# First-iteration reordering of the layer-norm statistics and bias-preparation steps on the Vector and GpSimd engines

A Trainium2 kernel in raw Bass, reviewed for correctness before it was run.

## The reference

~~~python
import numpy as np
import jax
import jax.numpy as jnp
def _softmax(x, axis=-1):
    return jax.nn.softmax(x, axis=axis)
def _gelu(x):
    return jax.nn.gelu(x, approximate=True)
def _silu(x):
    return jax.nn.silu(x)
def _sigmoid(x):
    return jax.nn.sigmoid(x)
def _layernorm(x, axis=-1, eps=1e-05):
    m = jnp.mean(x, axis=axis, keepdims=True)
    v = jnp.var(x, axis=axis, keepdims=True)
    return (x - m) / jnp.sqrt(v + eps)
def _scatter_add(tgt, idx, src, axis=0):
    return tgt.at[idx].add(src)
def _segment_sum(src, seg, n):
    return jax.ops.segment_sum(src, seg, n)
kernel_name = 'mk_xattn_seq_d2_seqx_r2_f2312b'
def setup_inputs(seed: int=0):
    np.random.seed(seed)
    _w = jnp.asarray
    def _rec_inputs():
        import jax
        import jax.numpy as jnp
        _rk = jax.random.key(seed)
        x = -0.000125 + 0.9999 * jax.random.normal(jax.random.fold_in(_rk, 1), (32, 256, 512), jnp.float32)
        _lenS = 256 - jax.random.randint(jax.random.fold_in(_rk, 7), (32,), 0, max(1, 256 // 4) + 1, jnp.int32)
        _lenS2 = 256 - jax.random.randint(jax.random.fold_in(_rk, 8), (32,), 0, max(1, 256 // 4) + 1, jnp.int32)
        _ctx_512P = jax.random.normal(jax.random.fold_in(_rk, 11), (32, 16, 256), jnp.float32)
        _ctx_512c = jax.random.dirichlet(jax.random.fold_in(_rk, 511), 0.3 * jnp.ones((16,), jnp.float32), (32, 256))
        _ctx_512t = jnp.einsum('bsk,bkd->bsd', _ctx_512c, _ctx_512P)
        _ctx_512t = _ctx_512t * jax.lax.rsqrt(jnp.mean(jnp.square(_ctx_512t)) + 1e-12) * 0.953939
        ctx_512 = 0.000227908 + 0.99994 * (_ctx_512t + 0.3 * jax.random.normal(jax.random.fold_in(_rk, 611), (32, 256, 256), jnp.float32))
        return (x, ctx_512)
    x, ctx_512 = _rec_inputs()
    def _L0_xattn_setup():
        import jax, jax.numpy as jnp
        import numpy as np
        B, T, E = (8, 2048, 512)
        M, L = (128, 256)
        EPS = 1e-06
        key = jax.random.key(seed)
        ks = jax.random.split(key, 5)
        return {'emb': jax.random.normal(ks[0], (B, T, E), dtype=jnp.float32), 'latent': jax.random.normal(ks[1], (B, M, L), dtype=jnp.float32), 'Wq': jax.random.normal(ks[2], (E, E), dtype=jnp.float32) * (1.0 / np.sqrt(E)), 'bq': jnp.zeros((E,), dtype=jnp.float32), 'Wk': jax.random.normal(ks[3], (L, E), dtype=jnp.float32) * (1.0 / np.sqrt(L)), 'bk': jnp.zeros((E,), dtype=jnp.float32), 'Wv': jax.random.normal(ks[4], (L, E), dtype=jnp.float32) * (1.0 / np.sqrt(L)), 'bv': jnp.zeros((E,), dtype=jnp.float32), 'gamma': jnp.ones((E,), dtype=jnp.float32), 'beta': jnp.zeros((E,), dtype=jnp.float32)}
    _L0_xattn_all = _L0_xattn_setup()
    _L0_xattn_in = {k: v for k, v in _L0_xattn_all.items() if k in ('Wq', 'bq', 'Wk', 'bk', 'Wv', 'bv', 'gamma', 'beta')}
    del _L0_xattn_all
    def _L1_xattn_setup():
        import jax, jax.numpy as jnp
        import numpy as np
        QUERY_DIM = 512
        KEY_DIM = 256
        HIDDEN_DIM = 512
        B, LQ, LK = (8, 1024, 1024)
        key = jax.random.key(seed)
        ks = jax.random.split(key, 10)
        s_q = 1.0 / np.sqrt(QUERY_DIM)
        s_k = 1.0 / np.sqrt(KEY_DIM)
        s_h = 1.0 / np.sqrt(HIDDEN_DIM)
        return {'query': jax.random.normal(ks[0], (B, LQ, QUERY_DIM), jnp.float32), 'key': jax.random.normal(ks[1], (B, LK, KEY_DIM), jnp.float32), 'Wq': jax.random.uniform(ks[2], (QUERY_DIM, HIDDEN_DIM), jnp.float32, -s_q, s_q), 'bq': jax.random.uniform(ks[3], (HIDDEN_DIM,), jnp.float32, -s_q, s_q), 'Wk': jax.random.uniform(ks[4], (KEY_DIM, HIDDEN_DIM), jnp.float32, -s_k, s_k), 'bk': jax.random.uniform(ks[5], (HIDDEN_DIM,), jnp.float32, -s_k, s_k), 'Wv': jax.random.uniform(ks[6], (KEY_DIM, HIDDEN_DIM), jnp.float32, -s_k, s_k), 'bv': jax.random.uniform(ks[7], (HIDDEN_DIM,), jnp.float32, -s_k, s_k), 'Wo': jax.random.uniform(ks[8], (HIDDEN_DIM, QUERY_DIM), jnp.float32, -s_h, s_h), 'bo': jax.random.uniform(ks[9], (QUERY_DIM,), jnp.float32, -s_h, s_h)}
    _L1_xattn_all = _L1_xattn_setup()
    _L1_xattn_in = {k: v for k, v in _L1_xattn_all.items() if k in ('Wq', 'bq', 'Wk', 'bk', 'Wv', 'bv', 'Wo', 'bo')}
    del _L1_xattn_all
    return {'x': x, 'ctx_512': ctx_512, 'L0_xattn_Wq': _L0_xattn_in['Wq'], 'L0_xattn_bq': _L0_xattn_in['bq'], 'L0_xattn_Wk': _L0_xattn_in['Wk'], 'L0_xattn_bk': _L0_xattn_in['bk'], 'L0_xattn_Wv': _L0_xattn_in['Wv'], 'L0_xattn_bv': _L0_xattn_in['bv'], 'L0_xattn_gamma': _L0_xattn_in['gamma'], 'L0_xattn_beta': _L0_xattn_in['beta'], 'L1_xattn_Wq': _L1_xattn_in['Wq'], 'L1_xattn_bq': _L1_xattn_in['bq'], 'L1_xattn_Wk': _L1_xattn_in['Wk'], 'L1_xattn_bk': _L1_xattn_in['bk'], 'L1_xattn_Wv': _L1_xattn_in['Wv'], 'L1_xattn_bv': _L1_xattn_in['bv'], 'L1_xattn_Wo': _L1_xattn_in['Wo'], 'L1_xattn_bo': _L1_xattn_in['bo']}
def reference(x, ctx_512, L0_xattn_Wq, L0_xattn_bq, L0_xattn_Wk, L0_xattn_bk, L0_xattn_Wv, L0_xattn_bv, L0_xattn_gamma, L0_xattn_beta, L1_xattn_Wq, L1_xattn_bq, L1_xattn_Wk, L1_xattn_bk, L1_xattn_Wv, L1_xattn_bv, L1_xattn_Wo, L1_xattn_bo):
    import jax
    import jax.numpy as jnp
    def _L0_xattn_ref(emb, latent, Wq, bq, Wk, bk, Wv, bv, gamma, beta):
        import jax, jax.numpy as jnp
        import numpy as np
        B, T, E = (8, 2048, 512)
        M, L = (128, 256)
        EPS = 1e-06
        q = jnp.einsum('bte,ef->btf', emb, Wq) + bq
        k = jnp.einsum('bml,le->bme', latent, Wk) + bk
        v = jnp.einsum('bml,le->bme', latent, Wv) + bv
        scale = 1.0 / jnp.sqrt(jnp.asarray(E, dtype=q.dtype))
        w = jnp.einsum('bte,bme->btm', q, k) * scale
        w = jax.nn.softmax(w, axis=1)
        pred = jnp.einsum('btm,bme->bte', w, v)
        x = pred + emb
        mu = jnp.mean(x, axis=-1, keepdims=True)
        var = jnp.var(x, axis=-1, keepdims=True)
        return (x - mu) * jax.lax.rsqrt(var + EPS) * gamma + beta
    def _L1_xattn_ref(query, key, Wq, bq, Wk, bk, Wv, bv, Wo, bo):
        import jax, jax.numpy as jnp
        import numpy as np
        QUERY_DIM = 512
        KEY_DIM = 256
        HIDDEN_DIM = 512
        B, LQ, LK = (8, 1024, 1024)
        scale = HIDDEN_DIM ** (-0.5)
        Q = jnp.einsum('bqd,dh->bqh', query, Wq) + bq
        K = jnp.einsum('bkd,dh->bkh', key, Wk) + bk
        V = jnp.einsum('bkd,dh->bkh', key, Wv) + bv
        scores = jnp.einsum('bqh,bkh->bqk', Q, K) * scale
        weights = jax.nn.softmax(scores, axis=-1)
        attended = jnp.einsum('bqk,bkh->bqh', weights, V)
        out = jnp.einsum('bqh,hd->bqd', attended, Wo) + bo
        return query + out
    x = _L0_xattn_ref(x, ctx_512, L0_xattn_Wq, L0_xattn_bq, L0_xattn_Wk, L0_xattn_bk, L0_xattn_Wv, L0_xattn_bv, L0_xattn_gamma, L0_xattn_beta)
    x = _L1_xattn_ref(x, ctx_512, L1_xattn_Wq, L1_xattn_bq, L1_xattn_Wk, L1_xattn_bk, L1_xattn_Wv, L1_xattn_bv, L1_xattn_Wo, L1_xattn_bo)
    return x
_drawn_inputs = setup_inputs
def setup_inputs(seed=0):
    import zlib
    import numpy as np
    out = dict(_drawn_inputs(seed))
    spreads = {'L0_xattn_bq': (0.0, 0.8),
     'L0_xattn_bk': (0.0, 0.1),
     'L0_xattn_bv': (0.0, 0.1),
     'L0_xattn_gamma': (1.0, 0.2),
     'L0_xattn_beta': (0.0, 0.1)}
    factors = {'L1_xattn_Wq': 2.779,
     'L1_xattn_bq': 8.0,
     'L1_xattn_Wk': 2.768,
     'L1_xattn_bk': 8.0,
     'L1_xattn_bv': 3.01}
    for name, (base, spread) in spreads.items():
        noise = np.random.default_rng([zlib.crc32(name.encode()), seed]).standard_normal(out[name].shape)
        drawn = base * np.exp(spread * noise) if base else spread * noise
        out[name] = jnp.asarray(drawn.astype(out[name].dtype))
    for name, factor in factors.items():
        out[name] = (out[name] * factor).astype(out[name].dtype)
    return out
~~~

## The kernel before

This version passed the check below.

Parts that the change does not touch are left out, as marked.

~~~python
from contextlib import ExitStack
import concourse.bass as bass
from concourse import mybir
F32 = mybir.dt.float32
F32R = mybir.dt.float32r
ALU = mybir.AluOpType
ACT = mybir.ActivationFunctionType
AX_X = mybir.AxisListType.X
P = 128
BANKS = 8
LOWEST = -3.4028235e38
EPS = 1e-6
FRONT = {"xT", "cT", "y", "s0", "rs", "wc", "pr"}
def tiles(name, n):
    return [(name, k) for k in range(n)]
STEADY = (tiles("xT", 4) + tiles("cT", 2) + tiles("y", 2) + tiles("nT", 4) + tiles("s0", 2)
          + tiles("y1", 2) + [("wc", 0), ("rs", 0), ("wc", 1)] + tiles("s1", 2) + tiles("pr", 2) + tiles("pt", 2)
          + [("pr", 2), ("pc", 0), ("pr", 3), ("pc", 1)] + tiles("out", 4))
PREP0 = [("wqT0", 0)] + tiles("wkT0", 2) + [("wqT0", 1), ("wqT0", 2), ("wqT0", 3)] + tiles("wqk0", 2)
PREP1A = tiles("wqT1", 4) + tiles("wkT1", 2) + tiles("wvT1", 2)
PREP1B = tiles("wqk1", 4)
PREP1C = [("wvo", 0), ("u1", 0), ("wvo", 1), ("c1", 0), ("bo1", 0)]
PREP_BANKS = (7, 3, 4, 0, 1, 2, 5, 6) + (0, 1, 2, 3, 4, 5) + (2, 3) + (6, 7, 2, 3) + (3, 1, 6, 0, 7)
def place_banks():
    bank, turn = {}, 0
    for t in STEADY:
        if t[0] == "rs":
            bank[t] = (turn + 4) % BANKS
        else:
            bank[t] = turn % BANKS
            turn += 1
# ... lines 32 to 34 left out
BANK = place_banks()
# ... lines 36 to 40 left out
FIRST = insert_after(front_only(STEADY), ("y", 1), tiles("u0", 1) + PREP1A)
FIRST = insert_after(FIRST, ("s0", 0), tiles("rb", 1))
FIRST = insert_after(FIRST, ("s0", 1), PREP1B)
FIRST = insert_after(FIRST, ("pr", 3), PREP1C)
FIRST = PREP0 + FIRST
LATE = (1, 2, 3)
BANK["late", 1], BANK["late", 2], BANK["late", 3] = 5, 0, 4
BEFORE_LAST = [t for t in STEADY if t[0] != "out" or t[1] not in LATE]
LAST = insert_after([t for t in STEADY if t[0] not in FRONT], ("nT", 3), [("late", 1)])
LAST = insert_after(LAST, ("y1", 1), [("late", 2)])
LAST = insert_after(LAST, ("pt", 0), [("late", 3)]) + [("end", 0)]
BANK["end", 0] = 0
class Iteration:
    def __init__(self, pairs, known, j=None):
        self.pairs, self.known, self.j = pairs, known, j
        self.front = j is not None or known < pairs
        self.back = j is not None or known > 0
        self.parity = known % 2
        self.before_last, self.last = j is None and known == pairs - 1, j is None and known == pairs
    def times(self, per, plus):
        return self.known * per + plus if self.j is None else self.j * (2 * per) + (self.known * per + plus)
    def loads(self):
        n = 16 * (self.known // 2 + 1)
        return n if self.j is None else self.j * 16 + n
    def next_loads(self):
        n = 16 * ((self.known + 1) // 2 + 1)
        return n if self.j is None else self.j * 16 + n
    @property
    def more(self):
# ... lines 70 to 81 left out
def two_cross_attentions(nc, x, ctx, wq0, bq0, wk0, bk0, wv0, bv0, gamma, beta,
                         wq1, bq1, wk1, bk1, wv1, bv1, wo1, bo1, out):
    S, T, D = x.shape
    M, C = ctx.shape[1:]
    PAIRS = S // 2
    KD, KC = D // P, C // P
    J = 2 * T // P
    RT, RM = T // P, M // P
    SCALE = float(D) ** -0.5
# ... lines 91 to 94 left out
    r0_rows = nc.dram_tensor("r0_rows", (J * P,), F32).ap()
    with ExitStack() as whole:
        def sb(name, shape, dt=F32, scope=whole):
            return scope.enter_context(nc.sbuf_tensor(name, shape, dt))
        def pair(name, shape, scope=whole):
            return sb(name + "_hi", shape, F32R, scope), sb(name + "_lo", shape, F32R, scope)
        def sem(name):
            return whole.enter_context(nc.semaphore(name))
        psum = [whole.enter_context(nc.psum_tensor(f"bank{b}", [P, 512], F32)) for b in range(BANKS)]
# ... lines 104 to 112 left out
        WQK = [pair("wqk0", [P, KD, C]), pair("wqk1", [P, KD, C])]
        WV0 = pair("wv0", [P, KC, D])
        WVO = pair("wvo", [P, KC, D])
# ... lines 116 to 119 left out
        XN = [sb("x_even", [P, J, D]), sb("x_odd", [P, J, D])]
# ... lines 121 to 123 left out
        XT = pair("xT", [P, KD, J * P])
        Y = pair("y", [P, KC, J * P])
        E0 = sb("e0", [P, 2, RM, T])
        N = sb("n", [P, J, D])
# ... lines 128 to 130 left out
        RB = sb("rb", [P, J * P])
# ... lines 132 to 139 left out
        W = pair("w", [P, 2, RM, T])
        WC = pair("wc", [P, 2, KC, T])
        CT, CN = [CT_even, CT_odd], [CN_even, CN_odd]
# ... lines 143 to 157 left out
        NT = pair("nT", [P, KD, J * P])
        Y1 = pair("y1", [P, KC, J * P])
        PT = pair("pt", [P, 2, RM, T])
        PC = pair("pc", [P, 2, KC, T])
        E1 = sb("e1", [P, 2, RT, M])
        R = sb("r", [P, J, D])
        r1s, negmx1, neg1, sum1, rinv1 = (sb(n, [P, J]) for n in ("r1s", "negmx1", "neg1", "sum1", "rinv1"))
        stats = sb("stats", [P, J, 6])
        mv = sb("mv", [P, J, 2])
        var_eps = sb("var_eps", [P, J])
        rstd, shift = sb("rstd", [P, J]), sb("shift", [P, RT])
        waited = sb("waited", [P, 2])
        minus_half = sb("minus_half", [P, J])
# ... lines 171 to 175 left out
        ROWS = 4
# ... lines 177 to 194 left out
        bias_ready, x_biased = sem("bias_ready"), sem("x_biased")
        stats_ready, mv_ready = sem("stats_ready"), sem("mv_ready")
        var_ready, rstd_ready, n_ready = sem("var_ready"), sem("rstd_ready"), sem("n_ready")
        shift_ready = sem("shift_ready")
# ... lines 199 to 211 left out
        def residual_of(it):
            return XN[1 - before_last.parity] if it.last else R
        def run(eng, iteration):
            iteration(Iteration(PAIRS, 0))
# ... lines 216 to 221 left out
        def _(sp):
# ... lines 223 to 260 left out
            def iteration(it):
                if it.more:
                    r0_made = known_early(it, it.times(1, 2))
                    r0_spread = known_early(it, it.times(16, 0)) if it.back else None
                    r0_in_rows = known_early(it, it.times(16, 16))
                    rb_free = known_early(it, it.times(J, J))
# ... lines 267 to 289 left out
                if it.last:
                    for j in range(J):
                        wait_emptied(sp, *((it, "late", j) if j in LATE else (before_last, "out", j)))
                    sp.dma_start(rows_of(out_rows, (PAIRS - 2) * J * P), R[:]).then_inc(rows_in_or_stored, 16)
                    for j in range(J - 1):
# ... lines 295 to 306 left out
        def _(pe):
# ... lines 308 to 339 left out
            def prepare0(it):
# ... lines 341 to 343 left out
                def product_of_block(k):
                    wait_emptied(pe, it, "wqT0", k)
                    g, h = divmod(k, 2)
                    dst = begin(it, "wqk0", g) if h == 0 else at(("wqk0", g))
                    terms = []
                    for e in range(KD):
# ... lines 350 to 464 left out
            def scores1(it):
                ct = CT[1 - it.parity]
                if it.last:
                    pe.wait_ge(hi["y1"], it.times(KC, 0))
                else:
                    for c in range(KC):
                        wait_emptied(pe, it, "y1", c)
                for b in range(2):
                    dst = begin(it, "s1", b)
                    for tt in range(RT):
                        t0 = b * T + tt * P
                        if it.last and (b, tt) == (0, 0):
# ... lines 477 to 508 left out
            def transpose_probs(it, b):
                wait_emptied(pe, it, "s1", b)
                transposes(it, "pt", b, [E1[:, b, tt, mt * P:(mt + 1) * P] for mt in range(RM) for tt in range(RT)])
            def apply(it, name, j, source, left, right):
                b, tt = divmod(j, RT)
                if tt == 0:
                    wait_emptied(pe, before_last if name == "late" else it, source, b)
                dst = begin(it, name, j)
                terms = []
# ... lines 518 to 520 left out
            def late_half(it, j, ct):
                b, tt = divmod(j, RT)
                dst = begin(it, "late", j) if ct == 0 else at(("late", j))
                mm = product(dst[:], passes([h[:, b, ct, tt * P:(tt + 1) * P] for h in PC],
                                            [h[:, ct, :] for h in WVO]), first=ct == 0, last=ct == KC - 1)
# ... lines 526 to 535 left out
            def last_output(it):
                j = J - 1
                b, tt = divmod(j, RT)
                for tile, cols in ((("out", j), slice(0, D // 2)), (("end", 0), slice(D // 2, D))):
                    dst = begin(it, *tile)
# ... lines 541 to 545 left out
            def iteration(it):
                begin_it = it.j is None and it.known == 0
                if begin_it:
                    prepare0(it)
                if it.front:
                    transpose_inputs(it)
                    project(it, "y", "xT", WQK[0], XT)
# ... lines 553 to 559 left out
                if begin_it:
                    scores0(it, (0,))
                    spread_first_r0(it)
                    scores0(it, (1,))
                elif it.front:
                    scores0(it)
                if begin_it:
# ... lines 567 to 569 left out
                if it.last:
                    wait_emptied(pe, before_last, "pc", 1)
                    late_half(it, 2, 0)
                if it.front:
                    weigh0(it, 0)
                    row_sums(it)
# ... lines 576 to 578 left out
                if it.last:
                    late_half(it, 2, 1)
                if it.front:
                    if begin_it:
                        pe.wait_ge(wv0_ready, 1)
# ... lines 584 to 593 left out
                for b in range(2):
                    if it.front and not it.before_last:
                        apply(it, "pr", 2 + b, "wc", WC, WV0)
                    if it.back:
# ... lines 598 to 601 left out
                if it.back:
                    if it.before_last:
                        first_output(it)
                    else:
                        for j in range(J - 1 if it.last else J):
                            apply(it, "out", j, "pc", PC, WVO)
                    if it.last:
# ... lines 609 to 613 left out
        def _(act):
            def round_bank(it, name, k, dst, bias=None):
                wait_filled(act, it, name, k)
                if bias is not None:
                    i = act.activation(dst, at((name, k))[:], ACT.Identity, bias=bias)
                else:
                    i = act.activation(dst, at((name, k))[:], ACT.Copy)
                i.then_inc(hi[name] if name in hi else prep_hi, 1)
            def copy_bank(it, name, k, dst):
                wait_filled(act, it, name, k)
# ... lines 624 to 626 left out
            def round_weights(it, L, k, scale):
                g, h = divmod(k, 2) if L == 0 else (k, 0)
                wait_filled(act, it, f"wqk{L}", g)
                act.activation(WQK[L][0][:, k, :], at((f"wqk{L}", g))[:, h * C:(h + 1) * C], ACT.Copy,
# ... lines 631 to 703 left out
            def softmax1(it):
                for b in range(2):
                    for tt in range(RT):
                        q = b * RT + tt
                        act.wait_ge(neg1_ready, it.times(J, q + 1 - J))
                        e = act.activation(E1[:, b, tt, :], at(("s1", b))[:, tt * M:(tt + 1) * M], ACT.Exp,
# ... lines 710 to 714 left out
            def normalise_first_rows(it):
                wait_filled(act, it, "nT", KD - 1)
                act.wait_ge(scaled_ready, it.times(J, 0))
                act.wait_ge(shift_ready, 1)
                for j in range(RT):
                    act.activation(N[:, j, :], XN[it.parity][:, j, :], ACT.Identity, scale=rstd[:, j:j + 1],
                                   bias=shift[:, j:j + 1]).then_inc(n_ready, 1)
# ... lines 722 to 739 left out
            def iteration(it):
                begin_it = it.j is None and it.known == 0
                if begin_it:
                    prepare0(it)
                if it.front:
                    for k in range(KD):
                        round_bank(it, "xT", k, XT[0][:, k, :])
# ... lines 747 to 755 left out
                if begin_it:
                    act.wait_ge(c_ready, 1)
                if it.front:
                    for c in range(KC):
                        round_bank(it, "y", c, Y[0][:, c, :], bias=ccol[0][:, c:c + 1])
# ... lines 761 to 768 left out
                if it.last:
                    row_terms(it, range(J), 1)
                    shifted_row_terms(it)
                if it.front:
                    exponentials0(it)
                    weights0(it)
# ... lines 775 to 777 left out
                if it.back:
                    for c in range(KC):
                        round_bank(it, "y1", c, Y1[0][:, c, :], bias=ccol[1][:, c:c + 1])
                if it.front and not begin_it:
                    for b in range(2):
                        round_bank(it, "wc", b, halves(WC[0], b))
# ... lines 784 to 795 left out
                if it.more and it.back:
                    next_row_terms0(it)
                if it.front and it.back and not it.before_last:
                    row_terms(it, (0, 1), 0)
            run(act, iteration)
        @block.vector
        def _(dve):
            counted = {"prep": 0, "dots": 0}
            def low(it, name, k, dst, high, bias=None, per=0, back=0):
                dve.wait_ge(hi[name], it.times(per, k + 1 - back * per))
                src = at((name, k))[:]
                if bias is not None:
                    i = dve.scalar_tensor_tensor(dst, src, bias, high.bitcast(F32), ALU.add, ALU.subtract)
                else:
                    i = dve.tensor_tensor(dst, src, high.bitcast(F32), ALU.subtract)
                i.then_inc(emptied[BANK[name, k]], 1)
# ... lines 812 to 823 left out
            def dot(dst, a, b, scratch, part=None):
                n = counted["dots"]
                counted["dots"] += 1
                if n >= J:
                    dve.wait_ge(dots_ready, n - J + 1)
                i = dve.tensor_tensor_reduce(scratch[:, n % J if part is None else part, :], a, b, 1.0, 0.0, ALU.mult, ALU.add, dst)
                i.then_inc(dots_ready, 1)
            def dots_done():
# ... lines 832 to 841 left out
            def prepare0(it):
                def cut_wq0(k):
                    dve.wait_ge(first_hi, k + 3 if k else 1)
                    part = slice(k * P, (k + 1) * P)
                    dve.tensor_tensor(WQT0[1][:, :, part], at(("wqT0", k))[:].rearrange("p (e d) -> p e d", e=KD),
# ... lines 847 to 868 left out
            def prepare1a(it):
                dve.wait_ge(loaded["cols"], 16 * 2)
                dve.tensor_scalar(gscale[:], gamma_col[:], SCALE, None, ALU.mult).then_inc(gscale_ready, 1)
                dve.wait_ge(rows_in_or_stored, 16 * ROWS)
                dve.tensor_tensor(bo1_b[:], bo1_b[:], beta_b[:], ALU.add).then_inc(beta_added, 1)
            def cut_v0(it):
                dve.wait_ge(wv0_hi, 1)
                dve.tensor_tensor(WV0[1][:], wv0_sb[:], WV0[0][:].bitcast(F32), ALU.subtract).then_inc(wv0_ready, 1)
            def prepare1b(it, g):
                for k in (2 * g, 2 * g + 1):
# ... lines 879 to 881 left out
                    low_weights(it, "wqk1", k, [[h[:, k, :] for h in WQK[1]]], [bank[:, 0:C]], [scale])
            def complete_bq1():
                dve.wait_ge(betaq_ready, KD)
                dve.wait_ge(bq1_loaded, 16)
                dve.tensor_tensor(betaq[:], bq1_col[:], betaq[:], ALU.add).then_inc(bq1_complete, 1)
            def column_terms1(it):
                wait_filled(dve, it, "c1")
                bank = at(("c1", 0))
                for c in range(KC):
                    q = slice(c * P, (c + 1) * P)
                    dve.tensor_tensor_reduce(E0[:, 0, 0, q], bank[:, q], ident[:], SCALE, 0.0,
                                             ALU.mult, ALU.add, ccol[1][:, c:c + 1])
                dve.tensor_scalar(ccol[1][:, KC:KC + 1], bank[:, C:C + 1], SCALE, None, ALU.mult)\
                   .then_inc(emptied[BANK["c1", 0]], 1)
            def finish_beta(it):
                dve.wait_ge(beta_added, 1)
                wait_filled(dve, it, "bo1")
                dve.tensor_tensor(beta_b[:], at(("bo1", 0))[:], bo1_b[:], ALU.add)\
                   .then_inc(emptied[BANK["bo1", 0]], 1)
            def low_wvo(it, c):
                low_weights(it, "wvo", c, [[h[:, c, :] for h in WVO]], [at(("wvo", c))[:]], [1.0])
            def first_row_terms0():
                dve.wait_ge(x_loaded[0], 16)
                wait_emptied(dve, Iteration(PAIRS, 0), "u0")
                for j in range(J):
                    if j:
                        dve.wait_ge(r0_ready, j)
                    dve.tensor_tensor_reduce(RB[:], XN[0][:, j, :], u_b[0][:], 1.0, 0.0, ALU.mult,
                                             ALU.add, r0[:, j:j + 1]).then_inc(r0_ready, 1)
                dve.wait_ge(r0_ready, J)
                dve.tensor_scalar(r0s[:], r0[:], ccol[0][:, KC:KC + 1], None, ALU.add).then_inc(r0s_ready, 1)
            def maxima0(it):
                begin_it = it.j is None and it.known == 0
                row_term = RB[:].rearrange("q (j p) -> q j p" if begin_it else "q (p j) -> q j p", j=J)
                for b in range(2):
                    if b == 0:
                        if begin_it:
                            wait_emptied(dve, it, "rb")
                        else:
                            dve.wait_ge(rb_loaded, it.times(16, 0))
                    wait_filled(dve, it, "s0", b)
                    dve.memset(waited[:, b:b + 1], 0.0)
                    for mt in range(RM):
                        q = b * RM + mt
                        i = dve.tensor_tensor_reduce(E0[:, b, mt, :].rearrange("q (j p) -> q j p", p=P),
                                                     probs0(b, mt).rearrange("q (j p) -> q j p", p=P),
                                                     row_term[:, b * RT:(b + 1) * RT, :], -1.0, -LOWEST, ALU.add, ALU.min,
                                                     neg0[:, q:q + 1])
                    i.then_inc(neg0_ready, 1)
            def maxima1(it):
                dve.wait_ge(r1s_ready, it.times(1, 0))
                for b in range(2):
                    wait_filled(dve, it, "s1", b)
                    q = slice(b * RT, (b + 1) * RT)
                    dve.tensor_reduce(negmx1[:, q], at(("s1", b))[:].rearrange("p (t m) -> p t m", t=RT), AX_X,
                                      ALU.max, negate=True).then_inc(negmx1_ready, 1)
                    dve.wait_ge(negmx1_ready, it.times(2, b - 1))
                    for q in range(b * RT, (b + 1) * RT):
                        dve.tensor_scalar(neg1[:, q:q + 1], negmx1[:, q:q + 1], r1s[:, q:q + 1], r1s[:, q:q + 1],
                                          ALU.subtract, ALU.add).then_inc(neg1_ready, 1)
            def normalise0(it):
                for b in range(2):
                    dve.wait_ge(exp0_ready, it.times(2, b + 1))
                    q = slice(b * RM, (b + 1) * RM)
                    dve.reciprocal(rinv0[:, q], sum0[:, q]).then_inc(rinv0_ready, 1)
                for b in range(2):
                    for mt in range(RM):
                        q = b * RM + mt
                        if mt == 0:
                            dve.wait_ge(hi["w"], it.times(2 * RM, (b + 1) * RM))
                        i = dve.scalar_tensor_tensor(W[1][:, b, mt, :], probs0(b, mt), rinv0[:, q:q + 1],
                                                     W[0][:, b, mt, :].bitcast(F32), ALU.mult, ALU.subtract)
                    i.then_inc(emptied[BANK["s0", b]], 1)
            def output(it, j, name="out", pair_of=None):
                wait_filled(dve, it, name, j)
                dve.wait_ge(resid_ready, (pair_of or it).times(J, j + 1 - J))
                r = residual_of(pair_of or it)
                dve.scalar_tensor_tensor(r[:, j, :], at((name, j))[:], rinv1[:, j:j + 1], r[:, j, :],
                                         ALU.mult, ALU.add).then_inc(emptied[BANK[name, j]], 1)
            def last_output(it):
                r = residual_of(it)
                for tile, cols in ((("out", J - 1), slice(0, D // 2)), (("end", 0), slice(D // 2, D))):
                    wait_filled(dve, it, *tile)
                    dve.wait_ge(resid_ready, it.times(J, 0))
                    dve.scalar_tensor_tensor(r[:, J - 1, cols], at(tile)[:, cols], rinv1[:, J - 1:J],
                                             r[:, J - 1, cols], ALU.mult, ALU.add).then_inc(emptied[BANK[tile]], 1)
            def norm_and_output(it):
                xn = XN[it.parity]
                def add(j):
                    wait_filled(dve, it, "pr", j)
                    dve.wait_ge(x_biased, it.times(J, j + 1))
                    dve.tensor_tensor(xn[:, j, :], at(("pr", j))[:], xn[:, j, :], ALU.add)\
                       .then_inc(emptied[BANK["pr", j]], 1)
                def statistics(j):
                    wait_emptied(dve, it, "pr", j)
                    dve.bn_stats(stats[:, j, :], xn[:, j, :]).then_inc(stats_ready, 1)
                def aggregate(b):
                    for j in range(b * RT, (b + 1) * RT):
                        dve.bn_aggr(mv[:, j, :], stats[:, j, :]).then_inc(mv_ready, 1)
                    dve.wait_ge(mv_ready, it.times(J, (b + 1) * RT))
                    q = slice(b * RT, (b + 1) * RT)
                    dve.tensor_scalar(var_eps[:, q], mv[:, q, 1], EPS, None, ALU.add).then_inc(var_ready, 1)
                def normalise(j):
                    dve.wait_ge(rstd_ready, it.times(2, j // RT + 1))
                    dve.tensor_scalar(N[:, j, :], xn[:, j, :], mv[:, j, 0:1], rstd[:, j:j + 1], ALU.subtract,
                                      ALU.mult).then_inc(n_ready, 1)
                def cut_pc(b):
                    low(it, "pc", b, halves(PC[1], b), halves(PC[0], b), per=2, back=1)
                def cut_pt(b):
                    low(it, "pt", b, halves(PT[1], b), halves(PT[0], b), per=2, back=1)
                if it.front:
                    add(0)
                    statistics(0)
                    add(1)
                if it.back:
                    cut_pt(0)
                    cut_pt(1)
                    if it.last:
                        output(it, 3, "late", before_last)
                if it.front:
                    statistics(1)
                if it.back:
                    wait_emptied(dve, it, "s1", 1)
                    if it.last:
                        wait_emptied(dve, it, "late", 3)
                    dve.reciprocal(rinv1[:], sum1[:]).then_inc(rinv1_ready, 1)
                if not it.back:
                    complete_bq1()
                if it.front:
                    dve.wait_ge(stats_ready, it.times(J, RT))
                    add(2)
                    aggregate(0)
                    statistics(2)
                if it.before_last:
                    add(3)
                    dve.wait_ge(rstd_ready, it.times(2, 1))
                    dve.scalar_tensor_tensor(shift[:], mv[:, 0:RT, 0], -1.0, rstd[:, 0:RT], ALU.mult,
                                             ALU.mult).then_inc(shift_ready, 1)
                    statistics(3)
                    dve.wait_ge(stats_ready, it.times(J, J))
                    aggregate(1)
                if it.back:
                    cut_pc(0)
                if it.front:
                    if it.back:
                        wait_filled(dve, it, "nT", KD - 1)
                        dve.wait_ge(scaled_ready, it.times(J, 0))
                    if not it.before_last:
                        normalise(0)
                        normalise(1)
                if it.before_last:
                    normalise(2)
                    normalise(3)
                elif it.front:
                    add(3)
                    if not it.back:
                        low_wvo(it, 0)
                    statistics(3)
                if it.back:
                    cut_pc(1)
                if it.back:
                    dve.wait_ge(rinv1_ready, it.times(1, 0))
                    output(it, 0)
                    if it.front and not it.before_last:
                        dve.wait_ge(stats_ready, it.times(J, J))
                    if not it.before_last:
                        output(it, 1)
                if it.front and not it.before_last:
                    if not it.back:
                        dve.wait_ge(stats_ready, it.times(J, J))
                    aggregate(1)
                if not it.back:
                    low_wvo(it, 1)
                    column_terms1(it)
                if it.back and not it.before_last:
                    output(it, 2)
                if it.front and not it.before_last:
                    normalise(2)
                    normalise(3)
                if it.last:
                    last_output(it)
                elif it.back and not it.before_last:
                    output(it, 3)
                if not it.back:
                    finish_beta(it)
            def halves(t, b):
                return t[:, b].rearrange("p k t -> p (k t)")
            def iteration(it):
                begin_it = it.j is None and it.known == 0
                if begin_it:
                    prepare0(it)
                if it.front:
                    for k in range(KD):
                        low(it, "xT", k, XT[1][:, k, :], XT[0][:, k, :], per=KD)
                    for c in range(KC):
                        low(it, "cT", c, CT[it.parity][1][:, c, :], CT[it.parity][0][:, c, :], per=KC)
                    if begin_it:
                        row_terms0(it)
                    for c in range(KC):
                        low(it, "y", c, Y[1][:, c, :], Y[0][:, c, :], bias=ccol[0][:, c:c + 1], per=KC)
                    if begin_it:
                        first_row_terms0()
                if begin_it:
                    prepare1a(it)
                    dve.wait_ge(hi["cn"], 1)
                    dve.tensor_tensor(CN[0][1][:], ctxn[:], CN[0][0][:].bitcast(F32), ALU.subtract).then_inc(cn_lo, 1)
                    cut_v0(it)
                if it.back:
                    for k in range(KD):
                        low(it, "nT", k, NT[1][:, k, :], NT[0][:, k, :], per=KD, back=1)
                if it.last:
                    output(it, 1, "late", before_last)
                if it.front:
                    maxima0(it)
                    normalise0(it)
                if begin_it:
                    prepare1b(it, 0)
                    low(it, "wc", 0, halves(WC[1], 0), halves(WC[0], 0), per=2)
                if it.back:
                    for c in range(KC):
                        low(it, "y1", c, Y1[1][:, c, :], Y1[0][:, c, :], bias=ccol[1][:, c:c + 1], per=KC, back=1)
                if it.front:
                    wait_filled(dve, it, "rs")
                    for j in range(J):
                        q = slice(j * P, (j + 1) * P)
                        i = dve.tensor_tensor_reduce(halves(E0, 0)[:, q], at(("rs", 0))[:, q], ident[:], 1.0, 0.0,
                                                     ALU.mult, ALU.add, rs[:, j:j + 1])
                    i.then_inc(emptied[BANK["rs", 0]], 1)
                    if begin_it:
                        prepare1b(it, 1)
                    for b in range(1 if begin_it else 0, 2):
                        low(it, "wc", b, halves(WC[1], b), halves(WC[0], b), per=2)
                if it.back:
# ... lines 1115 to 1120 left out
        def _(pool):
# ... lines 1122 to 1132 left out
            def beta_products():
                pool.wait_ge(rows_in_or_stored, 16 * ROWS)
                pool.wait_ge(dots_ready, KD + KC + 1)
                for e in range(KD):
                    wait_emptied(pool, Iteration(PAIRS, 0), "wqT1", e)
                    pool.tensor_tensor(N[:, e, :], wqT1[:, e, :], beta_b[:], ALU.mult).then_inc(betaq_products, 1)
            def bv_wo_sum(half):
                pool.wait_ge(bvwo_ready, KD + 2 - half)
                pool.tensor_tensor(bvwo[:, 0:half, :], bvwo[:, 0:half, :], bvwo[:, half:2 * half, :],
                                   ALU.add).then_inc(bvwo_ready, 1)
            def rstd_of(it, b):
                pool.wait_ge(var_ready, it.times(2, b + 1))
                q = slice(b * RT, (b + 1) * RT)
                pool.tensor_tensor(rstd[:, q], var_eps[:, q], minus_half[:, q], ALU.pow).then_inc(rstd_ready, 1)
            def row_products(it, blocks, back):
                for j in blocks:
                    pool.wait_ge(n_ready, it.times(J, max(j, blocks[-1]) + 1 - back * J))
                    if j >= 2:
                        pool.wait_ge(r1_ready, it.times(J, j - 1 - back * J))
                    pool.tensor_tensor(prod[j % 2][:], N[:, j, :], u_b[1][:], ALU.mult).then_inc(prod_ready, 1)
            def next_column_products(it, blocks=range(J)):
                if it.j is None and it.known == 0:
                    wait_emptied(pool, it, "u0")
                wait_filled(pool, it, "y", KC - 1)
                pool.wait_ge(x_loaded[1 - it.parity], it.next_loads())
                for j in blocks:
                    pool.tensor_tensor(xprod[:, j, :], XN[1 - it.parity][:, j, :], u_b[0][:], ALU.mult)\
                        .then_inc(xprod_ready, 1)
            def add_w_lo(it):
                wait_emptied(pool, it, "s0", 1)
                pool.tensor_tensor(w_lo_sum.rearrange("p (b t) -> p b t", b=2), W[1][:, :, 0, :].bitcast(F32),
                                   W[1][:, :, 1, :].bitcast(F32), ALU.add).then_inc(w_lo_added, 1)
            def add_bias(it):
                xn = XN[it.parity]
                for j in range(J):
                    pool.wait_ge(bias_ready, it.times(J, j + 1))
                    pool.tensor_tensor(xn[:, j, :], bias[j], xn[:, j, :], ALU.add).then_inc(x_biased, 1)
            def scale_n(it):
                if not it.last:
                    pool.wait_ge(rows_in_or_stored, it.times(16, 16 * (ROWS - 1)))
                r = residual_of(it)
                for j in range(J):
                    pool.wait_ge(n_ready, it.times(J, j + 1 - J))
                    pool.tensor_tensor(r[:, j, :], N[:, j, :], gamma_b[:], ALU.mult).then_inc(scaled_ready, 1)
            def add_beta(it, blocks):
                r = residual_of(it)
                for j in blocks:
                    pool.wait_ge(scaled_ready, it.times(J, j + 1 - J))
                    pool.tensor_tensor(r[:, j, :], r[:, j, :], beta_b[:], ALU.add).then_inc(resid_ready, 1)
            def iteration(it):
                begin_it = it.j is None and it.known == 0
                if it.back:
                    row_products(it, range(J) if it.last else (2, 3), 1)
                if begin_it:
                    pool.wait_ge(wv0_ready, 1)
                elif it.front:
                    cut_ctx(it)
                if begin_it:
                    beta_products()
                if it.back:
                    scale_n(it)
                if it.more and not begin_it:
                    next_column_products(it)
                if it.front:
                    add_w_lo(it)
                if begin_it:
                    next_column_products(it, range(J))
                if it.back:
                    add_beta(it, range(J))
                if it.front:
                    add_bias(it)
                if it.front:
                    rstd_of(it, 0)
                    if begin_it:
                        bv_wo_sum(2)
                        rstd_of(it, 1)
                        wait_emptied(pool, it, "u1")
                    if not it.before_last:
                        row_products(it, (0, 1), 0)
                    if begin_it:
                        bv_wo_sum(1)
                    else:
                        rstd_of(it, 1)
            def guarded(it):
                if it.j is None and it.known == 0:
                    iteration(it)
                    wait_emptied(pool, it, "bo1")
                else:
                    iteration(it)
            run(pool, guarded)
_INS = ['x', 'ctx_512', 'L0_xattn_Wq', 'L0_xattn_bq', 'L0_xattn_Wk', 'L0_xattn_bk', 'L0_xattn_Wv', 'L0_xattn_bv',
        'L0_xattn_gamma', 'L0_xattn_beta', 'L1_xattn_Wq', 'L1_xattn_bq', 'L1_xattn_Wk', 'L1_xattn_bk',
        'L1_xattn_Wv', 'L1_xattn_bv', 'L1_xattn_Wo', 'L1_xattn_bo']
def kernel(**inputs):
    import numpy as _np
    import concourse.bacc as _bacc
    from concourse import mybir as _mybir
    from concourse.bass_utils import run_bass_kernel_spmd as _run
    nc = _bacc.Bacc("TRN2", target_bir_lowering=False, num_devices=1)
    arrays, args = {}, []
    for name in _INS:
        a = _np.ascontiguousarray(inputs[name])
        arrays[f"in_{name}_dram"] = a
        args.append(nc.dram_tensor(f"in_{name}_dram", a.shape, _mybir.dt.from_np(a.dtype), kind="ExternalInput").ap())
    args.append(nc.dram_tensor("out_0_dram", inputs['x'].shape, _mybir.dt.float32, kind="ExternalOutput").ap())
    two_cross_attentions(nc, *args)
    r = _run(nc, [arrays], core_ids=[0])
    return r.results[0]["out_0_dram"]
~~~

## The change

In the first trip the Vector engine should aggregate the statistics of the first two row blocks as soon as they exist, so that GpSimd can compute their `rstd` sooner. The completion of the second layer's query bias is needed only for the later `c1` tile, so it moves behind the first two normalisations. On GpSimd the second half of the `bvwo` reduction follows the first at once, instead of waiting behind `u1` and the row products. All later trips keep their order.

~~~diff
--- before.py
+++ after.py
@@ -1005,10 +1005,13 @@
                     if it.last:
                         wait_emptied(dve, it, "late", 3)
                     dve.reciprocal(rinv1[:], sum1[:]).then_inc(rinv1_ready, 1)
                 if not it.back:
-                    complete_bq1()
-                if it.front:
+                    dve.wait_ge(stats_ready, RT)
+                    aggregate(0)
+                    add(2)
+                    statistics(2)
+                elif it.front:
                     dve.wait_ge(stats_ready, it.times(J, RT))
                     add(2)
                     aggregate(0)
                     statistics(2)
@@ -1032,8 +1035,10 @@
                 if it.before_last:
                     normalise(2)
                     normalise(3)
                 elif it.front:
+                    if not it.back:
+                        complete_bq1()
                     add(3)
                     if not it.back:
                         low_wvo(it, 0)
                     statistics(3)
@@ -1204,15 +1209,14 @@
                 if it.front:
                     rstd_of(it, 0)
                     if begin_it:
                         bv_wo_sum(2)
+                        bv_wo_sum(1)
                         rstd_of(it, 1)
                         wait_emptied(pool, it, "u1")
                     if not it.before_last:
                         row_products(it, (0, 1), 0)
-                    if begin_it:
-                        bv_wo_sum(1)
-                    else:
+                    if not begin_it:
                         rstd_of(it, 1)
             def guarded(it):
                 if it.j is None and it.known == 0:
                     iteration(it)
~~~

## The check

The check is the build for the chip, then a run in the instruction-level simulator with its race detector on. The run must end, and the outputs must be finite and agree with the reference within bounds. The ways it can end:

A. it passes
B. a data race: two accesses to the same memory (SBUF, PSUM or DRAM) that nothing orders, a PSUM bank conflict among them
C. a semaphore race: a wait that different increments can meet, or an increment or clear that is not ordered with a wait and can change what the wait sees
D. deadlock or hang: instructions wait on each other for ever, whether the build finds the cycle, the simulator stops, or the run times out
E. NaN or inf turns up in an output or on the way
F. wrong values: finite, but they differ from the reference by more than the check allows
G. a read of memory that was never written or still holds another tile's data, or an access out of bounds
H. the build refuses the kernel: no space, an operand or instruction that the hardware rules do not allow, or a check of the builder such as low-precision accumulation
I. the chip stops the program with an error

## The review, before the run

**Scope.** `not it.back` holds only for `Iteration(PAIRS, 0)`. Later trips with `it.front` take the `elif it.front` arm, which is the old text. On GpSimd the loop trips still run `row_products` and then `rstd_of(it, 1)`.

**Statistics.** With J=4 and RT=2, the new wait `stats_ready >= RT` equals the old `it.times(J, RT)`, which is 2 in trip 0. `aggregate(0)` reads only stats 0 and 1, and waits for `mv_ready >= 2` before `var_eps`. `add(2)` still waits for its `pr` fill and for `x_biased >= 3`. `statistics(2)` still waits for the emptied bank. Totals per trip stay at 4 for `stats_ready`, 4 for `mv_ready` and 2 for `var_ready`. Safe.

**`bvwo`.** With KD=4, `bv_wo_sum(2)` waits for 4 and makes 5. `bv_wo_sum(1)` waits for 5 and makes 6. The value 5 cannot arrive without the first sum, so the read after write on one engine is covered. The second sum needs nothing beyond what the first already needed, so placing it before `rstd_of(it, 1)` and the `u1` wait adds no cycle. Safe.

**Deadlock.** `complete_bq1` now sits behind `normalise(0)` and `normalise(1)`. These need `rstd_ready >= 1`, which comes from `rstd_of(it, 0)`, which needs `var_ready >= 1`, which is signalled by the earlier `aggregate(0)`. GpSimd must also finish four `add_bias` steps first, and none of them visibly needs `bq1_complete`. PE places `u1`, `wvo` and `c1` after `pr` 3, so `pr` 2 does not wait for the bias. The bias is still completed before `low_wvo(it, 0)` and `column_terms1`. No cycle found.

**PSUM.** `pr` 2 follows `wc` 0 in bank 0, and `pr` 3 uses bank 2. The order of tiles on PE and their drains on the Vector engine are unchanged.

**The buffer `N`.** This place deserves the least trust. In trip 0 `N` is scratch before it holds normalised rows:

`pool.tensor_tensor(N[:, e, :], wqT1[:, e, :], beta_b[:], ALU.mult).then_inc(betaq_products, 1)`

Some engine then sums each `N[:, e, :]` along the free dimension into `betaq` and counts `betaq_ready` to KD. No visible Vector, GpSimd or PSUM tile step does this, so it is almost certainly an accumulating activation on ScalarE in the hidden lines. `normalise(0)` and `normalise(1)` overwrite `N[:, 0, :]` and `N[:, 1, :]`, the same bytes as products 0 and 1.

Before the change, `complete_bq1` waited for `betaq_ready >= KD` ahead of every `normalise`. That wait also ordered the overwrite after the sums. Now the wait comes after two of the four overwrites. The explicit guards on `N` (`nT` filled, `scaled_ready`) apply only under `it.back`.

What remains is `rstd_ready >= 1`. It orders the write after GpSimd's product writes, so the write-after-write is closed. It also orders it after `bias_ready` 4, since all `add_bias` steps precede `rstd_of(it, 0)`. If `bias[j]` is made on ScalarE and the sums precede it there, the hazard is closed transitively. If the sums follow the bias, nothing orders ScalarE's reads of `N` against the Vector writes. The later `bvwo_ready` wait does not help, because it stands behind `rstd_of(it, 0)`.

The bias is on the path to `add(0)`, while `betaq` is needed only for `c1`. That makes sums after the bias the likelier order. Moving `complete_bq1` so far back also suggests that `betaq` arrived late. The engines are independent, as the Trainium skill's architecture page says, so timing that happens to work is not an order. Blocks 2 and 3 remain protected, because `complete_bq1` precedes `normalise(2)`.

**Numerics and shapes.** No operand, dtype or formula changes. If timing holds the values are identical, so a race report would come before wrong numbers.

Chances: A 0.41, B 0.50, C 0.01, D 0.03, E 0.01, F 0.02, G 0.01, H 0.005, I 0.005.

Forecast: B

## The result

The version failed with a data race.

~~~text
RaceCondition: Single-core race (core 0)
WRITE(n) without proper synchronization with prior op WRITE(n) which is Activation instruction #53, but this WRITE is only synchronized with Activation instructions through #48.
Prior Instruction I-1824 : ACT Activation wait:S[betaq_products]>=1 out=[dt.float32@n_set:[[2048, 128], [1, 512]], dt.float32@betaq_set:[[4, 128], [1, 1]]] in=[dt.float32@n_set:[[2048, 128], [1, 512]], 0, 1, 0] func=ActivationFunctionType.Copy  update:S[betaq_ready]++1
Current Instruction I-2360 : DVE TensorScalarPtr wait:S[rstd_ready]>=1 out=[dt.float32@n_set:[[2048, 128], [1, 512]]] in=[dt.float32@x_even_set:[[2048, 128], [1, 512]], dt.float32@mv_set:[[8, 128], [1, 1]], dt.float32@rstd_set:[[4, 128], [1, 1]]] op0=AluOpType.subtract reverse0=False op1=AluOpType.mult reverse1=False apply_transpose=False is_tensor_scalar_addr=False is_scalar_tensor_tensor=False is_tensor_tensor_scan=False negate_second_output=False  update:S[n_ready]++1
~~~

## The repair

A later version passed the same check. Against the failing version:

~~~diff
--- before.py
+++ after.py
@@ -1004,18 +1004,19 @@
                     wait_emptied(dve, it, "s1", 1)
                     if it.last:
                         wait_emptied(dve, it, "late", 3)
                     dve.reciprocal(rinv1[:], sum1[:]).then_inc(rinv1_ready, 1)
                 if not it.back:
                     dve.wait_ge(stats_ready, RT)
                     aggregate(0)
                     add(2)
                     statistics(2)
+                    complete_bq1()
                 elif it.front:
                     dve.wait_ge(stats_ready, it.times(J, RT))
                     add(2)
                     aggregate(0)
                     statistics(2)
                 if it.before_last:
                     add(3)
                     dve.wait_ge(rstd_ready, it.times(2, 1))
                     dve.scalar_tensor_tensor(shift[:], mv[:, 0:RT, 0], -1.0, rstd[:, 0:RT], ALU.mult,
@@ -1030,20 +1031,18 @@
                         wait_filled(dve, it, "nT", KD - 1)
                         dve.wait_ge(scaled_ready, it.times(J, 0))
                     if not it.before_last:
                         normalise(0)
                         normalise(1)
                 if it.before_last:
                     normalise(2)
                     normalise(3)
                 elif it.front:
-                    if not it.back:
-                        complete_bq1()
                     add(3)
                     if not it.back:
                         low_wvo(it, 0)
                     statistics(3)
                 if it.back:
                     cut_pc(1)
                 if it.back:
                     dve.wait_ge(rinv1_ready, it.times(1, 0))
                     output(it, 0)
@@ -1205,24 +1204,22 @@
                 if it.back:
                     add_beta(it, range(J))
                 if it.front:
                     add_bias(it)
                 if it.front:
                     rstd_of(it, 0)
                     if begin_it:
                         bv_wo_sum(2)
                         bv_wo_sum(1)
-                        rstd_of(it, 1)
                         wait_emptied(pool, it, "u1")
                     if not it.before_last:
                         row_products(it, (0, 1), 0)
-                    if not begin_it:
-                        rstd_of(it, 1)
+                    rstd_of(it, 1)
             def guarded(it):
                 if it.j is None and it.known == 0:
                     iteration(it)
                     wait_emptied(pool, it, "bo1")
                 else:
                     iteration(it)
             run(pool, guarded)
 _INS = ['x', 'ctx_512', 'L0_xattn_Wq', 'L0_xattn_bq', 'L0_xattn_Wk', 'L0_xattn_bk', 'L0_xattn_Wv', 'L0_xattn_bv',
         'L0_xattn_gamma', 'L0_xattn_beta', 'L1_xattn_Wq', 'L1_xattn_bq', 'L1_xattn_Wk', 'L1_xattn_bk',
~~~

## Which parts matter

Each of these was run through the same check:

- only the part of the repair at lines 1013 to 1013 (from `elif it.front:`) of the failing version: failed with a data race ("RaceCondition: Single-core race (core 0) / READ(betaq) without proper synchronization with prior op WRITE(betaq) which is DVE instruction #91, but this READ is only synchronized with DVE instructions through #89. / Prior Instruction I-2361 : DVE TensorTensor wait:S[bq1_loaded]>=16 out=[dt.float32@betaq_set:[[4, 128], [1, 4]]] in=[dt.float32@bq1_col_set:[[4, 128], [1, 4]], dt.float32@betaq_set:[[4, 128], [1, 4]]] op=AluOpType.add  update:S[bq1_complete]++1")
- the repair without its part at lines 1039 to 1040 (from `if not it.back:`) of the failing version: failed with a data race ("RaceCondition: Single-core race (core 0) / READ(betaq) without proper synchronization with prior op WRITE(betaq) which is DVE instruction #91, but this READ is only synchronized with DVE instructions through #89. / Prior Instruction I-2361 : DVE TensorTensor wait:S[bq1_loaded]>=16 out=[dt.float32@betaq_set:[[4, 128], [1, 4]]] in=[dt.float32@bq1_col_set:[[4, 128], [1, 4]], dt.float32@betaq_set:[[4, 128], [1, 4]]] op=AluOpType.add  update:S[bq1_complete]++1")
- the repair without its part at lines 1214 to 1214 (from `rstd_of(it, 1)`) of the failing version: failed with a data race ("RaceCondition: Single-core race (core 0) / WRITE(rstd) without proper synchronization with prior op WRITE(rstd) which is Pool instruction #26, but this WRITE is only synchronized with Pool instructions through #24. / Prior Instruction I-2955 :  PL TensorTensor wait:S[var_ready]>=2 out=[dt.float32@rstd_set+2:[[4, 128], [1, 2]]] in=[dt.float32@var_eps_set+2:[[4, 128], [1, 2]], dt.float32@minus_half_set+2:[[4, 128], [1, 2]]] op=AluOpType.pow  update:S[rstd_ready]++1")
- the repair without its part at lines 1218 to 1219 (from `if not begin_it:`) of the failing version: deadlocked ("DeadlockException: Deadlock detected! / simulate(): machine quiescent with 44 timeline(s) still parked — deadlock: /   core 0 I-1887: parked on DeviceAcquire { device: Engine { engine: Activation, component: WAIT_STAGE }, role: OTHER, parts: DeviceParts { mask: 65535, mode: 0 } }")
- only the part of the repair at lines 1039 to 1040 (from `if not it.back:`) of the failing version: failed with a data race, as before
- only the part of the repair at lines 1214 to 1214 (from `rstd_of(it, 1)`) of the failing version: failed with a data race, as before

## Why

**The fault.** `N` serves two purposes in the first trip. `beta_products` on GpSimd writes scratch products into it: `pool.tensor_tensor(N[:, e, :], wqT1[:, e, :], beta_b[:], ALU.mult).then_inc(betaq_products, 1)`. The tool's prior instruction, I-1824, is the ScalarE Copy that consumes one of them. It waits `S[betaq_products]>=1`, reads and rewrites `n_set` with no offset (block 0), writes a sum into `betaq_set` and increments `betaq_ready`. Later the Vector engine's `normalise(0)` writes the same block. That is I-2360, a subtract and multiply on `x_even_set`, `mv_set` and `rstd_set`, waiting only `S[rstd_ready]>=1`.

Before the change `complete_bq1()` stood ahead of every `normalise`. Its `dve.wait_ge(betaq_ready, KD)` asks for all four sums, so it also protected the bytes of `N`. The change moved the call below `normalise(0)` and `normalise(1)`. The guards `wait_filled(dve, it, "nT", KD - 1)` and `scaled_ready` stand under `if it.back` and do not run in the first trip.

What remains is `rstd_ready >= 1`. On GpSimd, `rstd_of(it, 0)` follows `beta_products` and `add_bias`, so the Vector write is ordered after the products and after the ScalarE work that GpSimd waited for. The tool says that this reaches ScalarE instruction #48, while the sum is #53, five later. Nothing orders the two writes.

**What cures it.** The repair puts `complete_bq1()` after `statistics(2)` in the `if not it.back:` arm, ahead of all `normalise` calls, and removes the later call. This is a real ordering: the Vector engine again waits for all four sums before it overwrites `N`. The early `aggregate(0)` is kept.

The two parts belong together. With the later call left in, the step runs twice and the tool reports a race on `betaq`: the prior write is Vector #91, and the reader is synchronised only through #89. The reader is not printed. The counts fit the second `complete_bq1()` reading the result of the first. If the first is #91, `statistics(2)` is #90 and `add(2)` is #89, and `statistics(2)` waits for exactly `add(2)`. On that reading the run got past `normalise(0)` and `normalise(1)` without the race on `N`, so the added line removes it.

**What has nothing to do with it.** The GpSimd lines move `rstd_of(it, 1)` behind `row_products`. They do not touch `N`'s missing wait, and the version before the change passed with `rstd_of(it, 1)` ahead of `row_products` in the first trip. Two of their failing partial runs show that the move must be whole:

- With the early call kept, `rstd` is written twice in the first trip, and the tool reports Pool #26 against #24.
- With `if not begin_it:` kept, the first trip never runs `rstd_of(it, 1)`. On the Vector engine `normalise(2)` comes before `finish_beta`, and it waits for `rstd_ready` 2 when only 1 arrives. On GpSimd the `bo1` wait in `guarded` comes after the first trip and before the next `rstd_of`, so GpSimd waits for that `finish_beta`. This chain is read from the code. The message names only a parked ScalarE instruction.

The early `bv_wo_sum(1)` stays in the repaired version and passes.

**Not settled.** The two `complete_bq1` parts without the GpSimd parts were not run. On the printed code they should suffice, but no run shows it. What #48 is, and whether block 1 would be reported next, is not shown.

## On a chip

It could do harm on a chip: the code leaves ScalarE's in-place sum and the Vector engine's normalisation of the same block unordered, and the Trainium skill's "The Big Picture" page says that engines run in parallel and synchronise only through semaphores. If the Vector write came first, `betaq` would sum normalised rows, and if the ScalarE write landed last, it would overwrite normalised rows. Whether the timing ever brings this about is not shown.

## The review in hindsight

The review chose the right letter and the right place. The deciding step was to ask what else the moved wait protected: "Before the change, `complete_bq1` waited for `betaq_ready >= KD` ahead of every `normalise`. That wait also ordered the overwrite after the sums." It then followed the one remaining wait, `rstd_ready >= 1`, back through GpSimd's program order and found that it covers the products and the biases but not necessarily the sums.

The open point was ScalarE's order of sums and biases, which lies in lines left out. The review marked it as open and kept a large chance for a pass. The tool's #53 against #48 shows that the sum is not among the ScalarE work that the wait covers.

The review spoke only of "ScalarE's reads of `N`". The instruction also writes `N` in place, which the printed code did not show.

## What to carry to other kernels

Before moving a wait later, list every buffer that it keeps safe, not only the value that its own step consumes. A scratch use of a large buffer may be protected only by a wait that names the small result made from it. Follow the remaining semaphores back through each engine's program order and see how far they reach on the engine that used the buffer last. When a step moves, count that each trip that needs it runs it exactly once: here a doubled step raced and a dropped one deadlocked.
